# A change to a kernel

A Trainium2 kernel in raw Bass. Each change is traced through the code before it is run; then its result is given, and at the end why.

## The inputs

From the reference program:

~~~python
kernel_name = 'mk_hybrid_d2_jaxref_r8_c460b9'
~~~

The reference program's inputs, by name, type and shape:

~~~text
L0_attn_a_x: float32 [1, 2048, 256]
L0_attn_a_Wq: float32 [256, 256]
L0_attn_a_Wk: float32 [256, 256]
L0_attn_a_Wv: float32 [256, 256]
L0_attn_a_Wo: float32 [256, 256]
L0_attn_b_Wq: float32 [256, 256]
L0_attn_b_Wk: float32 [256, 256]
L0_attn_b_Wv: float32 [256, 256]
L0_attn_b_Wo: float32 [256, 256]
L0_ffn_w_gate: float32 [1024, 256]
L0_ffn_w_up: float32 [1024, 256]
L0_ffn_w_down: float32 [256, 1024]
L1_attn_a_W_attn: float32 [256, 768]
L1_attn_a_W_proj: float32 [256, 256]
L1_attn_a_lambda_q1: float32 [256]
L1_attn_a_lambda_k1: float32 [256]
L1_attn_a_lambda_q2: float32 [256]
L1_attn_a_lambda_k2: float32 [256]
L1_attn_b_Wkv: float32 [256, 64]
L1_attn_b_Wkup: float32 [64, 256]
L1_attn_b_Wvup: float32 [64, 256]
L1_attn_b_Wq: float32 [256, 256]
L1_attn_b_Wqr: float32 [256, 64]
L1_attn_b_Wkr: float32 [64, 64]
L1_attn_b_Wo: float32 [256, 256]
L1_ffn_weight: float32 [256, 256]
L1_ffn_scale: float32 [256]
~~~

## The kernel

This version passes the check below. Parts that the changes do not touch are left out, as marked.

~~~python
from contextlib import ExitStack
import numpy as np
import concourse.bass as bass
from concourse import mybir
F32 = mybir.dt.float32
F32R = mybir.dt.float32r
BF16 = mybir.dt.bfloat16
I32 = mybir.dt.int32
ALU = mybir.AluOpType
ACT = mybir.ActivationFunctionType
AX = mybir.AxisListType
P = 128
T, D, HID = 2048, 256, 1024
H, DH = 16, 16
NB = T // P
CH = 512
NC = T // CH
BPC = CH // P
KD = D // P
HG = 4
NG = H // HG
PARTS = 2
PRODUCTS = ((0, 0), (0, 1), (1, 0))
PAIRS = HG // 2
HALF = P // 2
SROWS = len(PRODUCTS) * DH
MROW = SROWS
KROWS = SROWS + PARTS
ROPE = 64
LATENT = 64
LN_EPS = 1e-5
EPS = 1e-7
LOWEST = -3.0e38
LAMBDA_INIT = 0.2
DIFF_SCALE = (D // H // 2) ** -0.5
MAX_NORM = 0.99
LAG = 2
SETS = 3
RING2 = 3
SLOTS = 2
QRING = 3
VW = DH + 1
CELL = "mspmsp"
CELL_FIRST = "msmspp"
HALVES = CELL.count("p")
LEAD = 3
MTR_DUE, SUF_DUE, OTR_DUE = 1.6, 0.25, 3.5
class Count:
    def __init__(self, base=0):
        self.base, self.k = base, 0
    def next(self):
        self.k += 1
        return self.base + self.k
class Layer:
    def __init__(self, name, causal, zeros, rope, sem):
        self.name, self.causal, self.zeros, self.rope = name, causal, zeros, rope
        self.cells = [(c, g) for c in range(NC) for g in range(NG)]
        self.units, self.first, self.last = [], [], []
        for n, (c, g) in enumerate(self.cells):
            self.first.append(len(self.units))
            for sb in range(BPC * (c + 1) if causal else NB):
                self.units.append((n, sb, max(0, sb - BPC * c) * P if causal else 0))
            self.last.append(len(self.units) - 1)
        self.n_unit = len(self.units)
        masked = [u for u in range(self.n_unit) if self.diagonal(u)]
        self.mask_no = {u: HG * i for i, u in enumerate(masked)}
        self.jobs, self.cell_jobs = [], []
        for n, (c, g) in enumerate(self.cells):
            begin = len(self.jobs)
            for tb in range(BPC * c, BPC * (c + 1)):
                end = (tb + 1) * P if causal else T
                for i, s0 in enumerate(range(0, end, CH)):
                    w = min(CH, end - s0)
                    self.jobs += [(n, r, tb, i, s0, w, causal and s0 + w == end) for r in range(PAIRS)]
            self.cell_jobs.append(range(begin, len(self.jobs)))
        self.plan()
        s = lambda x: sem(f"{name}_{x}")
        self.k_in = [[s(f"k_in{h}{c}") for c in range(NC)] for h in range(2)]
        self.q_in = [s(f"q_in{i}") for i in range(QRING)]
        self.max_rows_in = s("max_rows_in")
        self.rope_in = s("rope_in")
        self.slot_ready = s("slot_ready")
        self.slot_free = s("slot_free")
        self.neg_ready = s("neg_ready")
        self.score_ready = s("score_ready")
        self.exp_done = s("exp_done")
        self.weight_done = s("weight_done")
        self.mask_done = s("mask_done")
        self.pv_done = s("pv_done")
        self.out_saved = s("out_saved")
        self.suffix_ready = s("suffix_ready")
        self.chain = s("chain")
    def diagonal(self, u):
        n, sb, off = self.units[u]
        return self.causal and sb >= BPC * self.cells[n][0]
    def rope_tile(self, tb, i):
        return (tb % BPC) * (tb // BPC + 1) + i
    def plan(self):
        due = []
        for n, (c, g) in enumerate(self.cells):
            end = self.first[n] - LEAD
            begin = self.first[n - 1] - LEAD if n else end
            steps = []
            if self.rope and g == 0:
                steps += [("ar", tb, i) for tb in range(BPC * c, BPC * (c + 1)) for i in range(c + 1)]
            steps += [("max", x) for x in self.cell_jobs[n]]
            due += [(begin + (end - begin) * (x + 1) / len(steps), step) for x, step in enumerate(steps)]
            due.append((end, ("neg", n)))
            due.append((self.first[n] - MTR_DUE, ("mtr", n)))
            if self.zeros:
                due.append((self.last[n] - SUF_DUE, ("suf", n)))
            due.append((self.last[n] + OTR_DUE, ("otr", n)))
        due = [step for _, step in sorted(due, key=lambda x: x[0])], [at for at, _ in sorted(due, key=lambda x: x[0])]
        self.steps, at = [], 0
        for u in range(self.n_unit + LAG):
            k = u - LAG
            order = CELL_FIRST if k > 0 and k in self.first else CELL
            seen = {"m": 0, "s": 0, "p": 0}
            for token in order:
                if token == "m":
                    while at < len(due[0]) and due[1][at] <= u + seen["m"] / order.count("m"):
                        self.steps.append(due[0][at])
                        at += 1
                if token == "s" and u < self.n_unit:
                    self.steps.append(("score", u, seen["s"]))
                if token == "p" and k >= 0:
                    self.steps.append(("pv", k, seen["p"]))
                seen[token] += 1
        self.steps += due[0][at:]
        self.ring = {}
        for step in self.steps:
            if step[0] in ("ar", "max", "mtr", "suf", "otr"):
                self.ring[step] = len(self.ring) + 1
def build(nc, a, out):
    nc.disable_value_cache = True
    ctx = ExitStack()
    with ctx:
        def sb(name, shape, dt=F32):
            return ctx.enter_context(nc.sbuf_tensor(name, shape, dt))
        def with_rounded(name, shape):
            at = nc.sbuf_base
            return sb(name, shape), nc.alloc_sbuf_tensor_at(name + "R", shape, F32R, offset=at)
        def sem(name):
            return ctx.enter_context(nc.semaphore(name))
        X = sb("X", [P, NB, D])
        HT = sb("HT", [P, NC, KD, CH])
        ON = HT[:].rearrange("p c k t -> p (c k t)").rearrange("p (b d) -> p b d", d=D)
        VX = sb("VX", [P, NB * H * VW + DH])
        VV = VX[:, 0:NB * H * VW].rearrange("p (b h d) -> p b h d", h=H, d=VW)
        KF, KS = with_rounded("KF", [P, NG * PAIRS * T])
        QF = KF[:, 2 * PAIRS * T:NG * PAIRS * T]
        QR, QS = with_rounded("QR", [P, QRING * PAIRS * CH])
        PF = sb("PF", [P, SETS * HG * CH])
        PT = PF[:].rearrange("p (u j t) -> p u j t", u=SETS, j=HG)
        WA, RSF = with_rounded("WA", [P, 6144])
        WB = sb("WB", [P, 4096])
        WC = sb("WC", [P, 2816])
        MASK = sb("MASK", [P, CH], BF16)
        JUNK = sb("JUNK", [P, CH], BF16)
        OS = sb("OS", [P, CH])
        IDF = sb("IDF", [P, P])
        ONE = sb("ONE", [P, P])
        LATER = sb("LATER", [P, P])
        MP = sb("MP", [P, NC, HG, BPC])
        MX = sb("MX", [P, 2, HG, BPC])
        NM = sb("NM", [P, HG, PARTS, BPC])
        EM = sb("EM", [P, 2, HG, BPC])
        MR = sb("MR", [P, P])
        RZ = sb("RZ", [P, BPC, HG])
        ST = sb("ST", [P, BPC, 6])
        MV = sb("MV", [P, BPC, 2])
        NW = sb("NW", [P, 8, BPC])
        LAM = sb("LAM", [P, 8])
        QSC = sb("QSC", [P, 1])
        SEL = sb("SEL", [P, 2])
        PS = ctx.enter_context(nc.psum_tensor("PS", [P, 8 * CH], F32))
        bank = lambda b, n=CH, o=0: PS[:, b * CH + o:b * CH + o + n]
        GT = QF[:, 0:4096].rearrange("p (m t) -> p m t", t=CH)
        LNH = QF[:, 4096:6144].rearrange("p (x b d) -> p x b d", x=2, d=D)
        OT = QF[:, 6144:8192].rearrange("p (x k t) -> p x k t", x=2, k=KD)
        TH = PF[:, 0:1024].rearrange("p (x t) -> p x t", x=2)
        TA = PF[:, 1024:2048].rearrange("p (x t) -> p x t", x=2)
        Y2 = PF[:, 2048:3072].rearrange("p (b d) -> p b d", d=D)
        CUM = PF[:, 2048:4096].rearrange("p (x k t) -> p x k t", x=2, k=KD)
        CKV = PF[0:LATENT, 3072:4096].rearrange("p (x t) -> p x t", x=2)
        VH = PF[:, 4096:5120].rearrange("p (k t) -> p k t", k=KD)
        VS = PF[:, 5120:6144].rearrange("p (x t) -> p x t", x=2)
        STG = PF[:, 4096:6144].rearrange("p (x i t) -> p x i t", x=2, i=PARTS)
        COS = QF[0:ROPE, 0:T]
        SIN = QF[0:ROPE, T:2 * T]
        RA = PF[0:ROPE, 1024:2048].rearrange("p (x t) -> p x t", x=2)
        WGT = WA[:, 0:2048].rearrange("p (k m) -> p k m", k=KD)
        WUT = WA[:, 2048:4096].rearrange("p (k m) -> p k m", k=KD)
        WDT = WA[:, 4096:6144].rearrange("p (m d) -> p m d", d=D)
        sq = lambda w, o: w[:, o:o + KD * D].rearrange("p (k n) -> p k n", k=KD)
        W0 = {x: sq(WB, 512 * i) for i, x in enumerate(("q", "k", "v", "o"))}
        WL = {x: sq(WB, 2048 + 512 * i) for i, x in enumerate(("q", "k", "v", "o"))}
        WAT = WB[:, 0:1536].rearrange("p (k n) -> p k n", k=KD)
        W1A = {"q": sq(WB, 1536), "k": sq(WB, 2048), "v": WAT[:, :, 2 * D:3 * D], "o": sq(WB, 2560)}
        HV = H * VW
        FE = WC[:, 0:NC * HV].rearrange("p (c f) -> p c f", f=HV)
        FB = WC[:, NC * HV:(NC + BPC - 1) * HV].rearrange("p (b f) -> p b f", f=HV)
        SUF = WC[:, 7 * HV:8 * HV].rearrange("p (b j d) -> p b j d", b=BPC, j=HG)
        RES = WC[:, 8 * HV:9 * HV].rearrange("p (b j d) -> p b j d", b=BPC, j=HG)
        W2 = {"q": sq(WC, 0), "o": sq(WC, 512)}
        WN = sq(WC, 1024)
        SCALE = WC[:, 1536:1792]
        WKV = WC[:, 1792:1920].rearrange("p (k n) -> p k n", k=KD)
        WQR = [WC[:, 1920 + 128 * i:2048 + 128 * i].rearrange("p (k n) -> p k n", k=KD) for i in range(2)]
        WKR = [WC[0:LATENT, 2176 + 64 * i:2240 + 64 * i] for i in range(2)]
        WKUP = WC[0:LATENT, 2304:2560]
        WVUP = WC[0:LATENT, 2560:2816]
        RS = RSF[:].rearrange("p (i t) -> p i t", t=T)
        XT = X[:].rearrange("p b d -> p (b d)")
        AR = [w[:, n * CH:(n + 1) * CH] for w in (WB, XT) for n in range(8)]
        ROPE_Q, ROPE_K = (0, 0), (1, 2)
        NAT = {"gate": QF[:, 0:2048].rearrange("p (m d) -> p m d", d=D),
               "up": QF[:, 2048:4096].rearrange("p (m d) -> p m d", d=D),
               "down": QF[:, 6144:8192].rearrange("p (r m) -> p r m", r=KD)}
        NATL = {x: PF[:, 2048 + 512 * i:2048 + 512 * (i + 1)].rearrange("p (e d) -> p e d", e=KD) for i, x in enumerate(("q", "k", "v", "o"))}
        LV = PF[:, 1024:2048].rearrange("p (i d) -> p i d", d=D)
        SQ = PF[:, 0:1024].rearrange("p (i d) -> p i d", d=D)
# ... lines 223 to 225 left out
        scr = {(L.name, w): nc.dram_tensor(f"parts_{L.name}_{w}", (PARTS, D, T), F32, kind="Internal").ap()
               for L in (L0, L1, L2) for w in "qk"}
        scr_x = nc.dram_tensor("residual", (P, NB, D), F32, kind="Internal").ap()
        scr_r = {w: nc.dram_tensor(f"rope_parts_{w}", (PARTS, ROPE, T), F32, kind="Internal").ap() for w in "qk"}
# ... lines 230 to 240 left out
        a_ready, a_free = sem("a_ready"), sem("a_free")
        tanh_ready = sem("tanh_ready")
        v_used = sem("v_used")
        norm_ready = sem("norm_ready")
        ones_in = sem("ones_in")
        rope_parts_ready = sem("rope_parts_ready")
        parts_out = [sem("parts_out0"), sem("parts_out1")]
        n2_ready, n2_tanh = sem("n2_ready"), sem("n2_tanh")
# ... lines 249 to 257 left out
        def each(*kinds):
            return [(k, c) for k in kinds for c in range(NC)]
        def wave(*kinds):
            return [(kinds[i], c) for t in range(2 * len(kinds) + NC) for i in range(len(kinds)) for c in [t - 2 * i] if 0 <= c < NC]
        start = wave("in", "p0")
        start.insert(start.index(("p0", 0)) + 1, ("wt", 0))
        PROGRAM = [("in", start), ("A", None), ("", wave("o0", "ffn", "lin", "ffn") + each("p1")), ("B", None),
                   ("", wave("o1", "hyp", "p2")), ("C", None), ("", wave("o2", "hypout"))]
        HAS_NORM = {"in", "o0", "ffn", "lin", "o1", "hyp", "o2"}
        OUTW = {"o0": W0["o"], "o1": W1A["o"], "o2": W2["o"], "lin": WL["o"]}
        PROJ = {"p0": (L0, W0, T ** -0.5), "p1": (L1, W1A, None), "p2": (L2, W2, (DH + ROPE) ** -0.5)}
        N_TRANSPOSED = 16
        BANKS = {"in": (0, 0), "wt": (0, N_TRANSPOSED), "p0": (4, 2), "p1": (4, 2), "p2": (8, 3), "o0": (2, 2), "o1": (2, 2), "o2": (2, 2),
                 "ffn": (18, 0), "lin": (6, 2), "hyp": (2, 0), "hypout": (2, 0)}
        D_COUNT, A_COUNT, HT_AT = {}, {}, []
        NORM_OF = {}
        d_total, a_total = 0, 0
        for kind, steps in PROGRAM:
# ... lines 276 to 292 left out
        L_KEY = {"a": "A", "b": "B", "c": "C"}
        block = ctx.enter_context(nc.Block())
        K_DMAS = 16 * 12
        Q_DMAS = 16 * 6
        ROW_DMAS = 16 * HG
        ROPE_DMAS = 16 * 6
        PARTS_ORDER = [("q", 0), ("q", 1), ("k", 0), ("k", 1)]
        N_CONST = 6
        passed = {n: sem(f"passed_{n}") for n in ("sp", "pool", "dve")}
        def settled(name, engine):
            engine.sem_inc(passed[name], 1)
        @block.sync
        def _(sp):
# ... lines 306 to 316 left out
            for i, x in enumerate(("lq1", "lk1", "lq2", "lk2")):
                sp.dma_start(LV[:, i, :], a[x].partition_broadcast(P)).then_inc(lam_in, 16)
            sp.dma_start(SEL[:], a["rows"]).then_inc(lam_in, 16)
            parts, rope_parts = Count(), Count()
            parts_at = {}
            def parts_to_dram(dst, rows, ready, count):
                n = parts.next() - 1
                sp.wait_ge(ready, count)
                sp.dma_start(dst, STG[0:rows, n % 2, :, :]).then_inc(parts_out[n % 2], 16)
            def one_rows(half):
                for h in range(2):
                    dst = KS[HALF * h + MROW:HALF * h + KROWS, half * 2 * PAIRS * T:(half + 1) * 2 * PAIRS * T].bitcast(F32)
                    src = ONE[0:PARTS, :].unsqueeze(1).to_broadcast([PARTS, 2 * PAIRS * NB, P])
                    sp.dma_start(dst.rearrange("i (n t) -> i n t", t=P), src).then_inc(ones_in, 16)
            def project(kind, c, d0):
                L = PROJ[kind][0]
                t = slice(c * CH, (c + 1) * CH)
                tiles = [(scr[L.name, w][:, e * P:(e + 1) * P, t], P) for w, e in PARTS_ORDER]
                if L.rope:
                    tiles += [(scr_r[w][:, :, t], ROPE) for w in "qk"]
                for n, (dst, rows) in enumerate(tiles):
                    if n == 0 and c > 0:
                        parts_in_dram(L, c - 1)
                        if c == 1:
                            for cell in range(QRING):
                                load_q(L, cell)
                    if n < len(PARTS_ORDER):
                        parts_to_dram(dst.rearrange("i f t -> f i t"), rows, d_free, d0 + n + 1)
                    else:
                        parts_to_dram(dst.rearrange("i f t -> f i t"), rows, rope_parts_ready, rope_parts.next())
                    if (kind, c, n) == ("p0", 1, 0):
                        sp.wait_ge(a_free, wt_done)
                    if c > 0:
                        load_k(L, 0, c - 1, range(6 * n // len(tiles), 6 * (n + 1) // len(tiles)))
                        if L.rope and n < 3:
                            load_rope(L, c - 1, range(n, n + 1))
                parts_at[L.name, c] = parts.k
            def head_rows(L, w, i, h, g, t):
                x = scr[L.name, w][i, g * HG * DH:(g + 1) * HG * DH, t]
                return x.rearrange("(r h d) t -> h d r t", h=2, d=DH)[h]
            def load_k(L, half, c, pieces=range(6)):
                t = slice(c * CH, (c + 1) * CH)
                for n in pieces:
                    product, h = n // 2, n % 2
                    row = HALF * h + product * DH
                    for g in (2 * half, 2 * half + 1):
                        x = KS[row:row + DH, g * PAIRS * T:(g + 1) * PAIRS * T].bitcast(F32)
                        sp.dma_start(x.rearrange("d (r t) -> d r t", r=PAIRS)[:, :, t], head_rows(L, "k", PRODUCTS[product][1], h, g, t))\
                            .then_inc(L.k_in[half][c], 16)
            def load_q(L, n):
                c, g = L.cells[n]
                t = slice(c * CH, (c + 1) * CH)
                for product in range(len(PRODUCTS)):
                    for h in range(2):
                        row = HALF * h + product * DH
                        x = QS[row:row + DH, n % QRING * PAIRS * CH:(n % QRING + 1) * PAIRS * CH].bitcast(F32)
                        sp.dma_start(x.rearrange("d (r t) -> d r t", r=PAIRS), head_rows(L, "q", PRODUCTS[product][0], h, g, t))\
                            .then_inc(L.q_in[n % QRING], 16)
            def parts_in_dram(L, c):
                for i in range(2):
                    sp.wait_ge(parts_out[i], 16 * ((parts_at[L.name, c] + 1 - i) // 2))
            def max_rows(L, n):
                sp.wait_ge(L.slot_free, L.ring["mtr", n])
                settled("sp", sp)
                k = PARTS * BPC
                for j in range(HG):
                    row = HALF * (j % 2) + MROW
                    at = (n % QRING * PAIRS + j // 2) * CH
                    dst = QS[row:row + PARTS, at:at + CH].bitcast(F32)
                    sp.dma_start(dst.rearrange("i (n t) -> i n t", t=P), MR[j * k:(j + 1) * k, :]).then_inc(L.max_rows_in, 16)
            def load_rope(L, c, pieces=range(3)):
                if c > 0 and pieces[0] == 0:
                    sp.wait_ge(L.rope_in, c * ROPE_DMAS)
                rq, rk, t = scr_r["q"], scr_r["k"], slice(c * CH, (c + 1) * CH)
                for i in pieces:
                    top, bottom = ((rq[0], rq[1]), (rk[0], rk[0]), (rk[1], rk[1]))[i]
                    sp.dma_start(RS[0:ROPE, i, t].bitcast(F32), top[:, t]).then_inc(L.rope_in, 16)
                    sp.dma_start(RS[ROPE:P, i, t].bitcast(F32), bottom[:, t]).then_inc(L.rope_in, 16)
            def attention(L):
                parts_in_dram(L, NC - 1)
                load_k(L, 0, NC - 1)
                if L.rope:
                    load_rope(L, NC - 1)
                one_rows(1)
                load_k(L, 1, 0)
                if not L.causal:
                    for c in range(1, NC):
                        load_k(L, 1, c)
                for n in range(len(L.cells)):
                    max_rows(L, n)
                    if L.causal and n in (0, 2, 4):
                        load_k(L, 1, n // 2 + 1)
                    if n > 0 and n + 2 < len(L.cells):
                        sp.wait_ge(L.score_ready, HG * (L.last[n - 1] + 1))
                        settled("sp", sp)
                        load_q(L, n + 2)
                if L.rope:
                    sp.wait_ge(L.slot_free, L.ring["max", len(L.jobs) - 1])
                    for c in range(NC):
                        b = slice(BPC * c, BPC * (c + 1))
                        sp.dma_start(X[:, b, :], scr_x[:, b, :]).then_inc(x_back, 16)
            sp.wait_ge(const_ready, N_CONST)
            one_rows(0)
            for kind, steps in PROGRAM:
                if steps is None:
                    attention(att[kind])
                    if kind == "A":
                        sp.wait_ge(L0.slot_free, len(L0.ring))
                        for dst, src in ((W2["q"], km(a["L1b_q"])), (W2["o"], km(a["L1b_o"])), (WN, km(a["hyp_w"])),
                                         (SCALE, a["hyp_scale"].partition_broadcast(P)),
                                         (WKV, km(a["kv"])), (WKUP, a["kup"]), (WVUP, a["vup"])):
                            sp.dma_start(dst, src).then_inc(w2_in, 16)
                        half = ROPE // 2
                        for i in range(2):
                            for h in range(2):
                                o = half * (h if i == 0 else 1 - h)
                                dst = slice(o, o + half)
                                src = slice(half * h, half * (h + 1))
                                sp.dma_start(WQR[i][:, :, dst], km(a["qr"])[:, :, src]).then_inc(w2_in, 16)
                                sp.dma_start(WKR[i][:, dst], a["kr"][:, src]).then_inc(w2_in, 16)
                    continue
                for k, c, d0, a0 in steps:
# ... lines 439 to 461 left out
            def link(ins):
                ins.then_inc(gp, 1)
                pool.wait_ge(gp, order.next())
            consts = Count()
            def constant(ins):
                ins.then_inc(const_ready, 1)
                pool.wait_ge(const_ready, consts.next())
# ... lines 469 to 483 left out
                def add(dst, x, y):
                    g_.tensor_tensor(dst, x, y, ALU.add).then_inc(L0.suffix_ready, 1)
                    pool.wait_ge(L0.suffix_ready, chain.next())
# ... lines 487 to 498 left out
            def attention(L):
                chain = Count()
                for u, (n, sb_, off) in enumerate(L.units):
                    if L.zeros and u == L.first[n] and n % NG == 0:
                        later_sums(n // NG, chain)
                    if L.diagonal(u):
                        for j in range(HG):
                            tile = PT[:, u % SETS, j, off:off + P]
                            pool.wait_ge(L.exp_done, HG * u + j + 1)
                            g_.affine_select(out=tile, in_=tile, compare_op=ALU.is_ge, fill=0.0, base=0,
                                             pattern=[[1, P]], channel_multiplier=-1).then_inc(L.mask_done, 1)
# ... lines 510 to 529 left out
        def _(pe):
            mm = nc.tensor.matmul
            nd, na = Count(), Count()
            def d_bank():
                n = nd.next() - 1
                if n >= 4:
                    pe.wait_ge(d_free, n - 3)
                return n % 4
            def a_bank():
                n = na.next() - 1
                if n >= 4:
                    pe.wait_ge(a_free, n - 3)
                return 4 + n % 4
            def over_k(dst, left, right, n=KD):
                for k in range(n):
                    ins = mm(dst, left(k), right(k), start=k == 0, stop=k == n - 1)
                return ins
            def rope_product(dst, left, l0, m, right, r0, n, start=True):
                for r in range(PARTS):
                    ins = mm(dst, RS[:, left[r], l0:l0 + m], RS[:, right[r], r0:r0 + n], start=start and r == 0, stop=r == PARTS - 1)
                return ins
# ... lines 551 to 569 left out
            def norm_transposes(n):
                pe.wait_ge(norm_ready, n + 1)
                for k in range(KD):
                    b = a_bank()
                    for i in range(BPC):
                        ins = nc.tensor.transpose(bank(b, P, i * P), LNH[:, n % 2, i, k * P:(k + 1) * P], IDF[:])
                    ins.then_inc(a_ready, 1)
            def token_major(left, right, n_k, ring, ready, wide=2):
                for h in range(BPC // 2):
                    b = ring()
                    for i in range(2):
                        ins = over_k(bank(b, D, i * D), lambda k: left(k, 2 * h + i), right, n_k)
                    ins.then_inc(ready, 1)
            def main(k, c, d0, a0):
# ... lines 584 to 590 left out
                if k in ("p0", "p1"):
                    L, W, _ = PROJ[k]
# ... lines 593 to 600 left out
                if k == "p2":
                    L, W, _ = PROJ[k]
# ... lines 603 to 619 left out
                if k in ("o0", "o1", "o2"):
                    for kk in range(KD):
# ... lines 622 to 624 left out
                        ins.then_inc(a_ready, 1)
                    pe.wait_ge(a_free, na.k)
                    token_major(lambda kk, i: OT[:, c % 2, kk, blk(i)], lambda kk: OUTW[k][:, kk, :], KD, d_bank, d_ready)
                if k == "ffn":
                    for m in range(HID // P):
                        for W in (WGT, WUT):
                            b = d_bank()
                            over_k(bank(b), lambda kk: W[:, kk, m * P:(m + 1) * P], ht).then_inc(d_ready, 1)
                    for h in range(BPC // 2):
                        b = d_bank()
# ... lines 635 to 640 left out
                if k == "lin":
                    for e in range(KD):
                        for w in ("v", "k", "q"):
                            b, ready = (a_bank(), a_ready) if w == "v" else (d_bank(), d_ready)
                            over_k(bank(b), lambda kk: WL[w][:, kk, e * P:(e + 1) * P], ht).then_inc(ready, 1)
                    pe.wait_ge(d_free, d0 + 2 * KD)
                    token_major(lambda kk, i: VH[:, kk, blk(i)], lambda kk: OUTW[k][:, kk, :], KD, d_bank, d_ready)
                if k in ("hyp", "hypout"):
                    token_major(lambda kk, i: HT[:, c, kk, blk(i)], lambda kk: WN[:, kk, :], KD, d_bank, d_ready)
            def attention(L):
                pe.wait_ge(d_free, D_COUNT[L_KEY[L.name]])
                pe.wait_ge(a_free, A_COUNT[L_KEY[L.name]])
                pe.wait_ge(const_ready, N_CONST)
                pe.wait_ge(ones_in, 16 * 2 * (2 + "abc".index(L.name)))
                keys = lambda g, r: (g * PAIRS + r) * T
                queries = lambda n, r: (n % QRING * PAIRS + r) * CH
                loaded = set()
                for step in L.steps:
                    if step in L.ring:
# ... lines 660 to 663 left out
                    if step[0] == "ar":
                        _, tb, i = step
                        if i == 0 and tb % BPC == 0:
                            pe.wait_ge(L.rope_in, (tb // BPC + 1) * ROPE_DMAS)
                        w = min(CH, (tb + 1) * P - i * CH)
                        rope_product(bank(slot, w), ROPE_Q, tb * P, P, ROPE_K, i * CH, w).then_inc(L.slot_ready, 1)
                    if step[0] == "max":
                        n, r, tb, i, s0, w, diag = L.jobs[step[1]]
                        c, g = L.cells[n]
                        if step[1] == L.cell_jobs[n][0]:
                            pe.wait_ge(L.q_in[n % QRING], (n // QRING + 1) * Q_DMAS)
                        for x in range(c + 1 if L.causal else NC):
                            if (g // 2, x) not in loaded:
                                loaded.add((g // 2, x))
                                pe.wait_ge(L.k_in[g // 2][x], K_DMAS)
                        o, t0 = keys(g, r) + s0, queries(n, r) + tb % BPC * P
                        for h in range(2):
                            rows = slice(HALF * h, HALF * h + SROWS)
                            ins = mm(bank(slot + h, w), QS[rows, t0:t0 + P], KS[rows, o:o + w], start=True, stop=True)
                        ins.then_inc(L.slot_ready, 1)
                    if step[0] == "mtr":
                        pe.wait_ge(L.neg_ready, step[1] + 1)
                        dst = bank(slot)[0:PARTS * HG * BPC, 0:P]
                        nc.tensor.transpose(dst, NM[:].rearrange("p j i n -> p (j i n)"), IDF[:]).then_inc(L.slot_ready, 1)
                    if step[0] == "suf":
                        c, g = L.cells[step[1]]
                        if g == 0:
                            pe.wait_ge(L.suffix_ready, BPC * (NC - 1) + (BPC - 1) * (c + 1))
                        f = slice(g * HG * VW, (g + 1) * HG * VW)
                        for i in range(BPC):
# ... lines 694 to 704 left out
                    if step[0] == "score":
                        _, u, r = step
                        n, sb_, off = L.units[u]
                        c, g = L.cells[n]
                        if u == L.first[n] and r == 0:
                            pe.wait_ge(L.max_rows_in, (n + 1) * ROW_DMAS)
                        e = HG * u + 2 * r
                        if e + 1 >= RING2:
                            pe.wait_ge(L.exp_done, e - RING2 + 2)
                        o, t0 = keys(g, r) + sb_ * P, queries(n, r)
                        for h in range(2):
                            rows = slice(HALF * h, HALF * h + KROWS)
                            ins = mm(bank(4 + (e + h) % RING2, CH - off), KS[rows, o:o + P], QS[rows, t0 + off:t0 + CH], start=True, stop=not L.rope)
                            if not L.rope:
                                ins.then_inc(L.score_ready, 1)
                        if L.rope:
                            for h in range(2):
                                rope_product(bank(4 + (e + h) % RING2, CH - off), ROPE_K, sb_ * P, P, ROPE_Q, c * CH + off, CH - off,
                                             start=False).then_inc(L.score_ready, 1)
                    if step[0] == "pv":
                        _, u, half = step
                        n, sb_, off = L.units[u]
# ... lines 727 to 742 left out
                        if half == HALVES - 1:
                            ins.then_inc(L.pv_done, 1)
                pe.wait_ge(L.slot_free, len(L.ring))
                pe.wait_ge(L.out_saved, len(L.cells))
            pe.wait_ge(const_ready, 1)
            norms = Count()
# ... lines 749 to 767 left out
        def _(act):
# ... lines 769 to 771 left out
            def take(dst, src_of, scale=1.0, rows=P):
                n = na.next() - 1
                act.wait_ge(a_ready, n + 1)
                src = src_of(4 + n % 4)
                if scale == 1.0:
                    return sc.copy(dst, src)
                return sc.mul(dst, src, scale)
            def weight_copies():
                for w in (WGT, WUT):
                    for k in range(KD):
                        for m in range(2):
                            take(w[:, k, m * CH:(m + 1) * CH], bank).then_inc(a_free, 1)
                for m in range(4):
                    take(WDT[:, 2 * m:2 * m + 2, :], lambda b: bank(b).rearrange("p (m d) -> p m d", d=D)).then_inc(a_free, 1)
                for w in ("q", "k", "v", "o"):
                    take(WL[w], lambda b: bank(b).rearrange("p (k e) -> p k e", k=KD)).then_inc(a_free, 1)
# ... lines 788 to 816 left out
            def norm_copies(c):
                for k in range(KD):
                    take(HT[:, c, k, :], bank).then_inc(a_free, 1)
            def attention(L):
                for step in L.steps:
                    if step[0] == "score":
                        _, u, r = step
                        n, sb_, off = L.units[u]
                        for j in (2 * r, 2 * r + 1):
                            e = HG * u + j
                            act.wait_ge(L.score_ready, e + 1)
                            if j == 0 and u >= SETS:
                                act.wait_ge(L.pv_done, u - SETS + 1)
                            sc.activation(PT[:, u % SETS, j, off:CH], bank(4 + e % RING2, CH - off), ACT.Exp).then_inc(L.exp_done, 1)
                        if L.zeros and u == L.first[n] and r == 0:
                            act.wait_ge(L.neg_ready, n + 1)
                            sc.activation(EM[:, n % 2], MX[:, n % 2], ACT.Exp, scale=-1.0).then_inc(L.weight_done, 1)
                    if step[0] == "pv" and step[2] == HALVES - 1 and step[1] in L.last:
                        n = L.last.index(step[1])
                        act.wait_ge(L.pv_done, step[1] + 1)
                        if n > 0:
                            act.wait_ge(L.slot_ready, L.ring["otr", n - 1])
                        sc.copy(OS[:], bank(7)).then_inc(L.out_saved, 1)
            gates = []
            for kind, steps in PROGRAM:
                if steps is None:
                    L = att[kind]
# ... lines 844 to 860 left out
            def link(*ins):
                for i in ins:
                    i.then_inc(vc, 1)
                    order.k += 1
                dve.wait_ge(vc, order.k)
            def bank_in():
                n = nd.next() - 1
                dve.wait_ge(d_ready, n + 1)
                return n % 4
            def rsqrt(dst, src, tmp):
                link(v.tensor_scalar(dst.bitcast(I32), src.bitcast(I32), 1, None, ALU.logical_shift_right))
                link(v.tensor_scalar(dst.bitcast(I32), dst.bitcast(I32), -1.0, float(0x5F3759DF), ALU.mult, ALU.add))
                for _ in range(3):
                    link(v.scalar_tensor_tensor(out=tmp, in0=dst, scalar=-0.5, in1=src, op0=ALU.mult, op1=ALU.mult))
                    link(v.tensor_tensor(tmp, tmp, dst, ALU.mult))
                    link(v.scalar_tensor_tensor(out=dst, in0=tmp, scalar=1.5, in1=dst, op0=ALU.add, op1=ALU.mult))
            norms = Count()
            def norm(c):
                n = norms.next() - 1
                link(*[v.bn_stats(ST[:, i, :], X[:, BPC * c + i, :]) for i in range(BPC)])
                link(*[v.bn_aggr(MV[:, i, :], ST[:, i, :]) for i in range(BPC)])
                link(v.tensor_scalar(NW[:, 0, :], MV[:, :, 1], LN_EPS, None, ALU.add))
                rsqrt(NW[:, 1, :], NW[:, 0, :], NW[:, 2, :])
                if n >= 2:
                    dve.wait_ge(a_free, HT_AT[n - 2])
                for i in range(BPC):
                    ins = v.tensor_scalar(LNH[:, n % 2, i, :], X[:, BPC * c + i, :], MV[:, i, 0:1], NW[:, 1, i:i + 1],
                                          ALU.subtract, ALU.mult)
                ins.then_inc(norm_ready, 1)
            def residual(c):
                for h in range(2):
                    b = bank_in()
                    x = X[:, BPC * c + 2 * h:BPC * c + 2 * h + 2, :]
                    ins = v.tensor_tensor(x, bank(b).rearrange("p (b d) -> p b d", d=D), x, ALU.add)
                    ins.then_inc(d_free, 1)
                    order_x(ins)
            def order_x(ins):
                dve.wait_ge(d_free, nd.k)
            def parts(rows, n):
                if n >= 2:
                    dve.wait_ge(parts_out[n % 2], 16 * (n // 2))
                link(v.tensor_copy(STG[0:rows, n % 2, 0, :].bitcast(F32R), TH[0:rows, n % 2, :]))
                v.tensor_tensor(STG[0:rows, n % 2, 1, :], TH[0:rows, n % 2, :], STG[0:rows, n % 2, 0, :], ALU.subtract)\
                    .then_inc(rope_parts_ready, 1)
# ... lines 905 to 1002 left out
                def clink(ins):
                    ins.then_inc(L.chain, 1)
                    dve.wait_ge(L.chain, chain.next())
# ... lines 1006 to 1079 left out
            def lambdas():
                dve.wait_ge(lam_in, 16 * 5)
                link(*[v.tensor_tensor_reduce(out=SQ[:, i, :], in0=LV[:, 2 * i, :], in1=LV[:, 2 * i + 1, :], scale=1.0, scalar=0.0,
                                              op0=ALU.mult, op1=ALU.add, accum_out=LAM[:, i:i + 1]) for i in range(2)])
                v.tensor_copy(LAM[:, 4:6], LAM[:, 0:2]).then_inc(lam_dots, 1)
                dve.wait_ge(lam_exp, 1)
                link(v.tensor_tensor(LAM[:, 6:7], LAM[:, 2:3], LAM[:, 3:4], ALU.subtract))
                link(v.tensor_scalar(LAM[:, 6:7], LAM[:, 6:7], LAMBDA_INIT, -DIFF_SCALE, ALU.add, ALU.mult))
                link(v.tensor_scalar(LAM[:, 7:8], SEL[:, 0:1], DIFF_SCALE, None, ALU.mult))
                v.scalar_tensor_tensor(out=QSC[:], in0=SEL[:, 1:2], scalar=LAM[:, 6:7], in1=LAM[:, 7:8], op0=ALU.mult,
                                       op1=ALU.add).then_inc(lam_done, 1)
# ... lines 1091 to 1105 left out
_NAMES = {"x": "L0_attn_a_x", "L0a_q": "L0_attn_a_Wq", "L0a_k": "L0_attn_a_Wk", "L0a_v": "L0_attn_a_Wv", "L0a_o": "L0_attn_a_Wo",
# ... lines 1107 to 1112 left out
def _shape_constants():
    inv = (1.0 / np.power(np.float32(10000.0), np.arange(0, ROPE, 2, dtype=np.float32) / np.float32(ROPE))).astype(np.float32)
    angle = np.outer(inv, np.arange(T, dtype=np.float32)).astype(np.float32)
    cos, sin = np.cos(angle).astype(np.float32), np.sin(angle).astype(np.float32)
    first = (np.arange(P) % DH < DH // 2).astype(np.float32)
    return {"cos": np.concatenate([cos, cos]), "sin": np.concatenate([-sin, sin]), "rows": np.stack([first, 1 - first], 1)}
def kernel(**inputs):
    import concourse.bacc as bacc
    from concourse.bass_utils import run_bass_kernel_spmd
    nc = bacc.Bacc("TRN2", target_bir_lowering=False, num_devices=1)
    given = {k: np.ascontiguousarray(inputs[n]) for k, n in _NAMES.items()}
    given.update(_shape_constants())
    arrays = {f"in_{k}": np.ascontiguousarray(x) for k, x in given.items()}
    aps = {k: nc.dram_tensor(f"in_{k}", x.shape, mybir.dt.from_np(x.dtype), kind="ExternalInput").ap() for k, x in given.items()}
    out = nc.dram_tensor("out_0", (1, T, D), F32, kind="ExternalOutput").ap()
    build(nc, aps, out)
    return run_bass_kernel_spmd(nc, [arrays], core_ids=[0]).results[0]["out_0"]
~~~

## The check

Each version is built for the chip and then run in the instruction-level simulator with its race detector on. The run must end, and the outputs must be finite and agree with the reference within bounds. A version can fail by a data race, a semaphore race, a deadlock, NaN or inf, wrong values, a read of memory that it has not written, or a refusal by the build. The simulator fills memory that was never written with NaN and refuses most reads of bytes that still belong to an earlier tile.

## Change 1, to the kernel above

~~~diff
--- before.py
+++ after.py
@@ -38,13 +38,13 @@
 SETS = 3
 RING2 = 3
 SLOTS = 2
-QRING = 3
+QRING = 4
 VW = DH + 1
 CELL = "mspmsp"
 CELL_FIRST = "msmspp"
 HALVES = CELL.count("p")
 LEAD = 3
-MTR_DUE, SUF_DUE, OTR_DUE = 1.6, 0.25, 3.5
+MTR_AFTER, SUF_DUE, OTR_DUE = 1.4, 0.25, 3.5
 class Count:
     def __init__(self, base=0):
         self.base, self.k = base, 0
@@ -72,13 +72,19 @@
                 for i, s0 in enumerate(range(0, end, CH)):
                     w = min(CH, end - s0)
                     self.jobs += [(n, r, tb, i, s0, w, causal and s0 + w == end) for r in range(PAIRS)]
+            if not causal:
+                self.jobs[begin:] = sorted(self.jobs[begin:], key=lambda x: x[4])
             self.cell_jobs.append(range(begin, len(self.jobs)))
+        at = [n % QRING for n in range(len(self.cells) - 1)] + [0]
+        self.q_slot = [(x, at[:n].count(x)) for n, x in enumerate(at)]
+        self.q_after = [max([m for m in range(n) if at[m] == at[n]], default=None) for n in range(len(at))]
         self.plan()
         s = lambda x: sem(f"{name}_{x}")
         self.k_in = [[s(f"k_in{h}{c}") for c in range(NC)] for h in range(2)]
         self.q_in = [s(f"q_in{i}") for i in range(QRING)]
         self.max_rows_in = s("max_rows_in")
         self.rope_in = s("rope_in")
+        self.rope_q_in = [s("rope_q_in0"), s("rope_q_in1")]
         self.slot_ready = s("slot_ready")
         self.slot_free = s("slot_free")
         self.neg_ready = s("neg_ready")
@@ -96,17 +102,28 @@
     def rope_tile(self, tb, i):
         return (tb % BPC) * (tb // BPC + 1) + i
     def plan(self):
-        due = []
+        ahead, marks = [], []
         for n, (c, g) in enumerate(self.cells):
-            end = self.first[n] - LEAD
-            begin = self.first[n - 1] - LEAD if n else end
-            steps = []
             if self.rope and g == 0:
-                steps += [("ar", tb, i) for tb in range(BPC * c, BPC * (c + 1)) for i in range(c + 1)]
-            steps += [("max", x) for x in self.cell_jobs[n]]
-            due += [(begin + (end - begin) * (x + 1) / len(steps), step) for x, step in enumerate(steps)]
-            due.append((end, ("neg", n)))
-            due.append((self.first[n] - MTR_DUE, ("mtr", n)))
+                ahead += [("ar", tb, i) for tb in range(BPC * c, BPC * (c + 1)) for i in range(c + 1)]
+            ahead += [("max", x) for x in self.cell_jobs[n]]
+            marks.append((self.first[n] - LEAD, len(ahead)))
+        pace = [marks[0]]
+        while pace[-1] != marks[-1]:
+            x0, y0 = pace[-1]
+            pace.append(max(marks[marks.index(pace[-1]) + 1:], key=lambda m: ((m[1] - y0) / (m[0] - x0), m[0])))
+        round_of = lambda k: float(np.interp(k, [y for _, y in pace], [x for x, _ in pace]))
+        due, soonest = [], -LEAD
+        for k, step in enumerate(ahead):
+            if step[0] == "max":
+                before = self.q_after[self.jobs[step[1]][0]]
+                if before is not None:
+                    soonest = max(soonest, self.first[before + 1] + 1)
+            due.append((max(round_of(k + 1), soonest), step))
+        done = {step: x for x, step in due}
+        for n in range(len(self.cells)):
+            due.append((done["max", self.cell_jobs[n][-1]], ("neg", n)))
+            due.append((done["max", self.cell_jobs[n][-1]] + MTR_AFTER, ("mtr", n)))
             if self.zeros:
                 due.append((self.last[n] - SUF_DUE, ("suf", n)))
             due.append((self.last[n] + OTR_DUE, ("otr", n)))
@@ -143,18 +160,19 @@
         def sem(name):
             return ctx.enter_context(nc.semaphore(name))
         X = sb("X", [P, NB, D])
-        HT = sb("HT", [P, NC, KD, CH])
+        HT, HTR = with_rounded("HT", [P, NC, KD, CH])
         ON = HT[:].rearrange("p c k t -> p (c k t)").rearrange("p (b d) -> p b d", d=D)
         VX = sb("VX", [P, NB * H * VW + DH])
         VV = VX[:, 0:NB * H * VW].rearrange("p (b h d) -> p b h d", h=H, d=VW)
         KF, KS = with_rounded("KF", [P, NG * PAIRS * T])
         QF = KF[:, 2 * PAIRS * T:NG * PAIRS * T]
-        QR, QS = with_rounded("QR", [P, QRING * PAIRS * CH])
+        QR, QS = with_rounded("QR", [P, (QRING - 1) * PAIRS * CH])
+        Q_AT = [QS[:, i * PAIRS * CH:(i + 1) * PAIRS * CH] for i in range(QRING - 1)] + [HTR[:, NC - 1].rearrange("p k t -> p (k t)")]
         PF = sb("PF", [P, SETS * HG * CH])
         PT = PF[:].rearrange("p (u j t) -> p u j t", u=SETS, j=HG)
         WA, RSF = with_rounded("WA", [P, 6144])
         WB = sb("WB", [P, 4096])
-        WC = sb("WC", [P, 2816])
+        WC, WCR = with_rounded("WC", [P, 2816])
         MASK = sb("MASK", [P, CH], BF16)
         JUNK = sb("JUNK", [P, CH], BF16)
         OS = sb("OS", [P, CH])
@@ -214,6 +232,7 @@
         XT = X[:].rearrange("p b d -> p (b d)")
         AR = [w[:, n * CH:(n + 1) * CH] for w in (WB, XT) for n in range(8)]
         ROPE_Q, ROPE_K = (0, 0), (1, 2)
+        RQ2 = WCR[:, 1792:2816].rearrange("p (x t) -> p x t", x=2)
         NAT = {"gate": QF[:, 0:2048].rearrange("p (m d) -> p m d", d=D),
                "up": QF[:, 2048:4096].rearrange("p (m d) -> p m d", d=D),
                "down": QF[:, 6144:8192].rearrange("p (r m) -> p r m", r=KD)}
@@ -242,7 +261,7 @@
         tanh_ready = sem("tanh_ready")
         v_used = sem("v_used")
         norm_ready = sem("norm_ready")
-        ones_in = sem("ones_in")
+        ones_in = [sem(f"ones_in{i}") for i in range(4)]
         rope_parts_ready = sem("rope_parts_ready")
         parts_out = [sem("parts_out0"), sem("parts_out1")]
         n2_ready, n2_tanh = sem("n2_ready"), sem("n2_tanh")
@@ -323,11 +342,11 @@
                 n = parts.next() - 1
                 sp.wait_ge(ready, count)
                 sp.dma_start(dst, STG[0:rows, n % 2, :, :]).then_inc(parts_out[n % 2], 16)
-            def one_rows(half):
+            def one_rows(half, done):
                 for h in range(2):
                     dst = KS[HALF * h + MROW:HALF * h + KROWS, half * 2 * PAIRS * T:(half + 1) * 2 * PAIRS * T].bitcast(F32)
                     src = ONE[0:PARTS, :].unsqueeze(1).to_broadcast([PARTS, 2 * PAIRS * NB, P])
-                    sp.dma_start(dst.rearrange("i (n t) -> i n t", t=P), src).then_inc(ones_in, 16)
+                    sp.dma_start(dst.rearrange("i (n t) -> i n t", t=P), src).then_inc(done, 16)
             def project(kind, c, d0):
                 L = PROJ[kind][0]
                 t = slice(c * CH, (c + 1) * CH)
@@ -338,7 +357,7 @@
                     if n == 0 and c > 0:
                         parts_in_dram(L, c - 1)
                         if c == 1:
-                            for cell in range(QRING):
+                            for cell in range(QRING - 1):
                                 load_q(L, cell)
                     if n < len(PARTS_ORDER):
                         parts_to_dram(dst.rearrange("i f t -> f i t"), rows, d_free, d0 + n + 1)
@@ -369,9 +388,9 @@
                 for product in range(len(PRODUCTS)):
                     for h in range(2):
                         row = HALF * h + product * DH
-                        x = QS[row:row + DH, n % QRING * PAIRS * CH:(n % QRING + 1) * PAIRS * CH].bitcast(F32)
+                        x = Q_AT[L.q_slot[n][0]][row:row + DH].bitcast(F32)
                         sp.dma_start(x.rearrange("d (r t) -> d r t", r=PAIRS), head_rows(L, "q", PRODUCTS[product][0], h, g, t))\
-                            .then_inc(L.q_in[n % QRING], 16)
+                            .then_inc(L.q_in[L.q_slot[n][0]], 16)
             def parts_in_dram(L, c):
                 for i in range(2):
                     sp.wait_ge(parts_out[i], 16 * ((parts_at[L.name, c] + 1 - i) // 2))
@@ -381,8 +400,7 @@
                 k = PARTS * BPC
                 for j in range(HG):
                     row = HALF * (j % 2) + MROW
-                    at = (n % QRING * PAIRS + j // 2) * CH
-                    dst = QS[row:row + PARTS, at:at + CH].bitcast(F32)
+                    dst = Q_AT[L.q_slot[n][0]][row:row + PARTS, j // 2 * CH:(j // 2 + 1) * CH].bitcast(F32)
                     sp.dma_start(dst.rearrange("i (n t) -> i n t", t=P), MR[j * k:(j + 1) * k, :]).then_inc(L.max_rows_in, 16)
             def load_rope(L, c, pieces=range(3)):
                 if c > 0 and pieces[0] == 0:
@@ -392,12 +410,19 @@
                     top, bottom = ((rq[0], rq[1]), (rk[0], rk[0]), (rk[1], rk[1]))[i]
                     sp.dma_start(RS[0:ROPE, i, t].bitcast(F32), top[:, t]).then_inc(L.rope_in, 16)
                     sp.dma_start(RS[ROPE:P, i, t].bitcast(F32), bottom[:, t]).then_inc(L.rope_in, 16)
+            def load_rope_q(L, c):
+                t = slice(c * CH, (c + 1) * CH)
+                sp.dma_start(RQ2[ROPE:P, c % 2, :].bitcast(F32), scr_r["q"][0][:, t]).then_inc(L.rope_q_in[c % 2], 16)
             def attention(L):
                 parts_in_dram(L, NC - 1)
                 load_k(L, 0, NC - 1)
                 if L.rope:
                     load_rope(L, NC - 1)
-                one_rows(1)
+                    for c in range(2):
+                        load_rope_q(L, c)
+                one_rows(1, ones_in[1 + "abc".index(L.name)])
+                sp.wait_ge(a_free, A_COUNT[L_KEY[L.name]])
+                load_q(L, QRING - 1)
                 load_k(L, 1, 0)
                 if not L.causal:
                     for c in range(1, NC):
@@ -406,17 +431,21 @@
                     max_rows(L, n)
                     if L.causal and n in (0, 2, 4):
                         load_k(L, 1, n // 2 + 1)
-                    if n > 0 and n + 2 < len(L.cells):
+                    for m in range(len(L.cells)):
+                        if n > 0 and L.q_after[m] == n - 1:
+                            sp.wait_ge(L.score_ready, HG * (L.last[n - 1] + 1))
+                            settled("sp", sp)
+                            load_q(L, m)
+                    if L.rope and n in (NG, 2 * NG):
                         sp.wait_ge(L.score_ready, HG * (L.last[n - 1] + 1))
-                        settled("sp", sp)
-                        load_q(L, n + 2)
+                        load_rope_q(L, n // NG + 1)
                 if L.rope:
                     sp.wait_ge(L.slot_free, L.ring["max", len(L.jobs) - 1])
                     for c in range(NC):
                         b = slice(BPC * c, BPC * (c + 1))
                         sp.dma_start(X[:, b, :], scr_x[:, b, :]).then_inc(x_back, 16)
             sp.wait_ge(const_ready, N_CONST)
-            one_rows(0)
+            one_rows(0, ones_in[0])
             for kind, steps in PROGRAM:
                 if steps is None:
                     attention(att[kind])
@@ -651,9 +680,8 @@
                 pe.wait_ge(d_free, D_COUNT[L_KEY[L.name]])
                 pe.wait_ge(a_free, A_COUNT[L_KEY[L.name]])
                 pe.wait_ge(const_ready, N_CONST)
-                pe.wait_ge(ones_in, 16 * 2 * (2 + "abc".index(L.name)))
+                pe.wait_ge(ones_in[0], 16 * 2)
                 keys = lambda g, r: (g * PAIRS + r) * T
-                queries = lambda n, r: (n % QRING * PAIRS + r) * CH
                 loaded = set()
                 for step in L.steps:
                     if step in L.ring:
@@ -671,15 +699,15 @@
                         n, r, tb, i, s0, w, diag = L.jobs[step[1]]
                         c, g = L.cells[n]
                         if step[1] == L.cell_jobs[n][0]:
-                            pe.wait_ge(L.q_in[n % QRING], (n // QRING + 1) * Q_DMAS)
-                        for x in range(c + 1 if L.causal else NC):
-                            if (g // 2, x) not in loaded:
-                                loaded.add((g // 2, x))
-                                pe.wait_ge(L.k_in[g // 2][x], K_DMAS)
-                        o, t0 = keys(g, r) + s0, queries(n, r) + tb % BPC * P
+                            x, use = L.q_slot[n]
+                            pe.wait_ge(L.q_in[x], (use + 1) * Q_DMAS)
+                        if (g // 2, i) not in loaded:
+                            loaded.add((g // 2, i))
+                            pe.wait_ge(L.k_in[g // 2][i], K_DMAS)
+                        o, t0, Q = keys(g, r) + s0, r * CH + tb % BPC * P, Q_AT[L.q_slot[n][0]]
                         for h in range(2):
                             rows = slice(HALF * h, HALF * h + SROWS)
-                            ins = mm(bank(slot + h, w), QS[rows, t0:t0 + P], KS[rows, o:o + w], start=True, stop=True)
+                            ins = mm(bank(slot + h, w), Q[rows, t0:t0 + P], KS[rows, o:o + w], start=True, stop=True)
                         ins.then_inc(L.slot_ready, 1)
                     if step[0] == "mtr":
                         pe.wait_ge(L.neg_ready, step[1] + 1)
@@ -708,19 +736,27 @@
                         c, g = L.cells[n]
                         if u == L.first[n] and r == 0:
                             pe.wait_ge(L.max_rows_in, (n + 1) * ROW_DMAS)
+                            if n == NG // 2:
+                                pe.wait_ge(ones_in[1 + "abc".index(L.name)], 16 * 2)
                         e = HG * u + 2 * r
                         if e + 1 >= RING2:
                             pe.wait_ge(L.exp_done, e - RING2 + 2)
-                        o, t0 = keys(g, r) + sb_ * P, queries(n, r)
+                        o, t0, Q = keys(g, r) + sb_ * P, r * CH, Q_AT[L.q_slot[n][0]]
                         for h in range(2):
                             rows = slice(HALF * h, HALF * h + KROWS)
-                            ins = mm(bank(4 + (e + h) % RING2, CH - off), KS[rows, o:o + P], QS[rows, t0 + off:t0 + CH], start=True, stop=not L.rope)
+                            ins = mm(bank(4 + (e + h) % RING2, CH - off), KS[rows, o:o + P], Q[rows, t0 + off:t0 + CH], start=True, stop=not L.rope)
                             if not L.rope:
                                 ins.then_inc(L.score_ready, 1)
                         if L.rope:
+                            if u == L.first[n] and g == 0 and r == 0:
+                                pe.wait_ge(L.rope_q_in[c % 2], 16 * (c // 2 + 1))
                             for h in range(2):
-                                rope_product(bank(4 + (e + h) % RING2, CH - off), ROPE_K, sb_ * P, P, ROPE_Q, c * CH + off, CH - off,
-                                             start=False).then_inc(L.score_ready, 1)
+                                half = slice(ROPE * h, ROPE * (h + 1))
+                                q = RS[half, ROPE_Q[0], c * CH + off:(c + 1) * CH] if h == 0 else RQ2[half, c % 2, off:CH]
+                                mm(bank(4 + (e + h) % RING2, CH - off), RS[half, ROPE_K[1], sb_ * P:(sb_ + 1) * P], q, start=False, stop=False)
+                            for h in range(2):
+                                mm(bank(4 + (e + h) % RING2, CH - off), RS[:, ROPE_K[0], sb_ * P:(sb_ + 1) * P],
+                                   RS[:, ROPE_Q[0], c * CH + off:(c + 1) * CH], start=False, stop=True).then_inc(L.score_ready, 1)
                     if step[0] == "pv":
                         _, u, half = step
                         n, sb_, off = L.units[u]
~~~

### Trace

1. The diff, hunk by hunk.
- Constants: `QRING` 3 to 4; `MTR_DUE` becomes `MTR_AFTER = 1.4`.
- `Layer.__init__`: non-causal jobs sorted by `i`; new `q_slot`, `q_after`, and semaphores `rope_q_in[0..1]`.
- `plan`: new due times for `ar`, `max`, `neg`, `mtr`.
- Buffers: `HTR` and `WCR` are F32R views of `HT` and `WC`; `QR` keeps 3 slots; `Q_AT[3]` is the last chunk of `HT`; `RQ2` is `WC` columns 1792 to 2816.
- `ones_in` becomes four semaphores.
- SP: `one_rows(half, done)`, three early `load_q`, a fourth in `attention`, `load_rope_q`, refills by `q_after`.
- PE: `ones_in` wait split, `k_in` wait per tile, `Q_AT` operands, a new rope product.

2. Slots and counts. `at` is 0,1,2,3 repeated for cells 0 to 14, then 0 for cell 15. Slot 3 serves cells 3, 7, 11. Cell 15 has `q_slot` (0, 4), since cells 0, 4, 8, 12 precede it, and PE waits `(use + 1) * Q_DMAS` = 5 × 96. Refills: SP iteration n loads every m with `q_after[m] == n - 1`: n=1 loads 4, n=11 loads 14, n=12 loads nothing, n=13 loads 15. Initial loads are 0, 1, 2 and then 3. Each cell is loaded once, and each refill waits `score_ready >= HG * (L.last[n - 1] + 1)`, the end of the slot's old reader. The old maximum rows sit in the same slot and are covered by that wait.

3. Slot 3 inside `HT`. One chunk is KD × CH = 1024 columns, equal to PAIRS × CH. Can the load hit live `HT` data? `parts_in_dram(L, NC - 1)` follows every q/k tile's wait (and the rope tiles' `rope_parts_ready` wait), and `sp.wait_ge(a_free, A_COUNT[...])` covers the ACT copies and the v tiles. So the projections have finished with the chunk. `ON` aliases `HT`: chunk 3 is blocks 12 to 15, produced from cells 12 to 15. Cell 12's output needs its PV matmuls, which follow all scores of cell 11 on PE, where matmuls complete in program order. That is why cell 15 is sent to slot 0. No overlap remains.

4. Views and space. `with_rounded` takes `nc.sbuf_base` just before the allocation; `X` and `WB` before them are 16 KiB each, so no padding shifts the base. No buffer grows. DMA writes go through `.bitcast(F32)` and matmuls read F32R, with the rounded parts from DRAM as the source, as for `KS`.

5. `RQ2` over `WC`. The columns hold `WKV`, `WQR`, `WKR`, `WKUP`, `WVUP`, used by p2; `W2`, `WN` and `SCALE` end at 1792 and survive for o2 and hypout. `load_rope_q` writes partitions 64 to 127, so the latent weights on 0 to 63 are untouched. `WKV` and `WQR` feed tiles that SP has waited for. `SUF` and `RES` lie there too, but belong to the layer with `zeros`, not the rope layer. Closed by `parts_in_dram(L, NC - 1)` ahead of the load.

6. `rope_q_in`. Chunks 0, 1 load at the start; chunk 2 at n=4 and chunk 3 at n=8, after scores of cells 0–3 and 0–7. The waits are 16, 16, 32, 32 by `16 * (c // 2 + 1)`. Missing `settled` there? At n=4 the refill of cell 7 has just passed the same wait value, followed by `settled`; at n=8 cell 11 does so.

7. Rope arithmetic. `RS` index 0 is q0 over q1, index 1 is k0 twice, index 2 is k1 twice. The old pair gave k0q0+k0q1+k1q0+k1q1. The new half product gives k1q0 for both heads (rows 0–63 from `RS`, 64–127 from `RQ2`), and the full one k0q0+k0q1. Only k1q1 is dropped, the product that `PRODUCTS` also omits. Flags are start on QK, none on the half, stop on the full one. PSUM: is one bank hit by two row tiles at once? Bank e sees rows 0–49, then 0–63; bank e+1 sees 64–113, then 64–127. The Trainium skill's PSUM page names different row tiles in one bank as the hazard; here each bank keeps its tile until the 128-row matmul, which also followed a half-array QK before. Widths agree: CH - off on all.

8. `ones_in`. Half 0 rows are outside `QF` and `load_k` writes rows up to 47 only, so one fill lasts. Half 1 is refilled per layer and waited for at n=2, the first score with g=2. The `max` products read SROWS = 48 rows, not the ones rows. Count 32 matches two DMAs.

9. `k_in`. The `max` of tile i waits for `k_in[g // 2][i]`; the scores of that cell read only tiles its own maxima visited. The sort by `i` for the non-causal layer changes order only; `MP` has an NC axis for the tiles, though the DVE lines are left out.

10. Plan by hand, causal without rope. Marks are (-3,8), (1,16), (5,24), (9,32), (13,48), ... (141,320). The steepest slope from the first is to (13,48), 2.5; then (45,120), 2.25; (93,224), 2.17; then 2. Cells 0–3 are done at -3, 0.2, 3.4, 6.6. With rope the first slope is 48/16 = 3: done -3, -0.33, 2.33, 5. Gaps of at least 2.67 exceed 1.4, so each `mtr` n stays before `neg` n+1 and the single `NM` keeps its order. Every done time is at most first - 3, so `mtr` is at most first - 1.6, before the score that needs it. The `soonest` clamp never binds: cell 4 starts near 7 against 5, cell 15 near 125 against 113.

11. Deadlock? Cell n+3's maxima wait for a load at SP iteration n, which needs `mtr` n and scores of cell n-1. `soonest` = first[n]+1 puts both earlier on PE. Cell 15 needs iteration 13 and scores of cell 12, with start 125 > first[13] = 112. SP's `max_rows(3)` sits behind cell 1's scores at most, and PE reaches `mtr` 3 at 8.0, after them. No cycle.

12. Earlier `neg` against `MX`/`EM`. In the causal layer `neg` 3 falls at 6.6, now before `suf` 1 at 6.75. `MX[:, 1]`: ACT reads it in unit 4 before its third exp; PE's score of unit 5 waits `exp_done` 19, which includes that third exp, and cell 3's last maxima follow on PE. So the read precedes the overwrite. `EM[:, 1]` is rewritten at unit 12 after `score_ready`, behind `max_rows_in` and `mtr` 3 at 8.0, later than `suf` 1. If `EM` is read in `suf`, it stays ordered; those DVE lines are left out.

13. `MR` is single. With rope, `mtr` 2 falls at 3.73, before cell 1's first score at 4, so PE's `max_rows_in` wait no longer stands ahead of it. Whether DVE itself waits on `max_rows_in` before rewriting `MR` lies in left-out lines. Nothing printed shows its absence, so no fault is derived.

14. Weighing. Slots, aliases, counts, flags and due times all close on printed lines. The riskiest new access is slot 3 in `HT`, closed by `sp.wait_ge(a_free, ...)` and by cell 15 going to slot 0. The remaining doubt is a data race on `MR` through unseen DVE waits. The forecast is a pass.

Verdict before the run: it passes the check (chance of passing: 77 in 100).

### Result

The version passed the check. It also gave the right result on a Trainium2 chip.

## Why change 1 passed

A near version failed with a semaphore race:

~~~text
SemaphoreRace: SP (I-186) increments semaphore 197:ones_in from 32 to 48 and is not ordered after PE (I-2570)'s wait for it >= 32, which can be met by SP (I-77) (incremented it to 16), SP (I-78) (incremented it to 32) and also by SP (I-78) (incremented it to 32) and this update: on hardware the wait may pass after either.
~~~

From that version to this one (the hunks that bear on the fault; 11 others are left out):

~~~diff
--- before.py
+++ after.py
@@ -251,5 +262,5 @@
         v_used = sem("v_used")
         norm_ready = sem("norm_ready")
-        ones_in = sem("ones_in")
+        ones_in = [sem(f"ones_in{i}") for i in range(4)]
         rope_parts_ready = sem("rope_parts_ready")
         parts_out = [sem("parts_out0"), sem("parts_out1")]
@@ -332,9 +343,9 @@
                 sp.wait_ge(ready, count)
                 sp.dma_start(dst, STG[0:rows, n % 2, :, :]).then_inc(parts_out[n % 2], 16)
-            def one_rows(half):
+            def one_rows(half, done):
                 for h in range(2):
                     dst = KS[HALF * h + MROW:HALF * h + KROWS, half * 2 * PAIRS * T:(half + 1) * 2 * PAIRS * T].bitcast(F32)
                     src = ONE[0:PARTS, :].unsqueeze(1).to_broadcast([PARTS, 2 * PAIRS * NB, P])
-                    sp.dma_start(dst.rearrange("i (n t) -> i n t", t=P), src).then_inc(ones_in, 16)
+                    sp.dma_start(dst.rearrange("i (n t) -> i n t", t=P), src).then_inc(done, 16)
             def project(kind, c, d0):
                 L = PROJ[kind][0]
@@ -411,5 +421,7 @@
                     for c in range(2):
                         load_rope_q(L, c)
-                one_rows(1)
+                one_rows(1, ones_in[1 + "abc".index(L.name)])
+                sp.wait_ge(a_free, A_COUNT[L_KEY[L.name]])
+                load_q(L, QRING - 1)
                 load_k(L, 1, 0)
                 if not L.causal:
@@ -432,5 +446,5 @@
                         sp.dma_start(X[:, b, :], scr_x[:, b, :]).then_inc(x_back, 16)
             sp.wait_ge(const_ready, N_CONST)
-            one_rows(0)
+            one_rows(0, ones_in[0])
             for kind, steps in PROGRAM:
                 if steps is None:
@@ -667,7 +681,6 @@
                 pe.wait_ge(a_free, A_COUNT[L_KEY[L.name]])
                 pe.wait_ge(const_ready, N_CONST)
-                pe.wait_ge(ones_in, 16 * 2 * (1 + "abc".index(L.name)))
+                pe.wait_ge(ones_in[0], 16 * 2)
                 keys = lambda g, r: (g * PAIRS + r) * T
-                queries = lambda n, r: (n % QRING * PAIRS + r) * CH
                 loaded = set()
                 for step in L.steps:
@@ -724,12 +738,12 @@
                             pe.wait_ge(L.max_rows_in, (n + 1) * ROW_DMAS)
                             if n == NG // 2:
-                                pe.wait_ge(ones_in, 16 * 2 * (2 + "abc".index(L.name)))
+                                pe.wait_ge(ones_in[1 + "abc".index(L.name)], 16 * 2)
                         e = HG * u + 2 * r
                         if e + 1 >= RING2:
                             pe.wait_ge(L.exp_done, e - RING2 + 2)
-                        o, t0 = keys(g, r) + sb_ * P, queries(n, r)
+                        o, t0, Q = keys(g, r) + sb_ * P, r * CH, Q_AT[L.q_slot[n][0]]
                         for h in range(2):
                             rows = slice(HALF * h, HALF * h + KROWS)
-                            ins = mm(bank(4 + (e + h) % RING2, CH - off), KS[rows, o:o + P], QS[rows, t0 + off:t0 + CH], start=True, stop=not L.rope)
+                            ins = mm(bank(4 + (e + h) % RING2, CH - off), KS[rows, o:o + P], Q[rows, t0 + off:t0 + CH], start=True, stop=not L.rope)
                             if not L.rope:
                                 ins.then_inc(L.score_ready, 1)
~~~

The place that broke in the near version is the early start on PE: the ones rows for keys of half 1 may be filled later, so the single `ones_in` wait was split.

In the near version PE waited `16 * 2 * (1 + "abc".index(L.name))`, which is 32 for layer a. SP's `one_rows(1)` could raise the same semaphore meanwhile. The message names this: I-77 and I-78 bring it to 32, but I-78 with I-186 (32 to 48) could also meet the wait, leaving I-77's fill unproved.

The Trainium skill's DMA page gives the mechanism: a DMA runs on up to 16 engines that finish independently, so DMAs in flight on one semaphore can fill each other's count.

Now `ones_in[0]` receives only the two DMAs of `one_rows(0, ones_in[0])` and is awaited at 32, its total. Each layer's refill uses `ones_in[1 + "abc".index(L.name)]`, also awaited at 32, at `n == NG // 2`. No other increment can meet either wait.

The original kernel was protected by awaiting 64 for layer a, the sum of all four DMAs issued so far; the next layer's refill follows PE's projections. The rule comes from the message and that page.

The trace in hindsight. Step 8 decided it, though it only matched "Count 32" to two DMAs and never asked which other increments could meet the wait. It also says "`load_k` writes rows up to 47 only": it writes 0 to 47 and 64 to 111, so ones rows 48, 49, 112 and 113 are still spared.

The recounted slots, due times (0.2, 3.4, 6.6; rope -0.33, 2.33, 5) and waits hold. Step 11's "PE reaches `mtr` 3 at 8.0, after them" is true only of the causal layer without rope: with rope `mtr` 3 falls at 5 + 1.4 = 6.4, before cell 1's last scores at unit 7, so that sentence does not cover the rope layer; the pass shows no deadlock there. Steps 3, 5, 9, 12 and 13 leaned partly on left-out lines. The pass shows the checker found no race on `MR` or `EM`; any DVE wait behind that stays unprinted. The right chip result agrees.

To carry over. When one wait on a DMA semaphore is split into an earlier and a later one, check whether increments meant for the later wait can already be in flight at the earlier without being ordered after the increments that it counts; if so, give each its own semaphore.
